# A change to a kernel

A Trainium2 kernel in raw Bass. Each change is traced through the code before it is run; then its result is given, and at the end why.

## The inputs

From the reference program:

~~~python
kernel_name = 'mk_adaln_d1_jaxref_r8_f7d8bc'
~~~

The reference program's inputs, by name, type and shape:

~~~text
L0_attn_x: float32 [16, 512, 128]
L0_attn_Win: float32 [128, 256]
L0_attn_bin_: float32 [256]
L0_attn_Bp: float32 [256, 16]
L0_attn_Cp: float32 [16, 256]
L0_attn_Dp: float32 [256]
L0_attn_Wout: float32 [256, 128]
L0_attn_bout: float32 [128]
L0_ffn_Wr: float32 [128, 8]
L0_ffn_br: float32 [8]
L0_ffn_W1: float32 [8, 128, 512]
L0_ffn_b1: float32 [8, 512]
L0_ffn_g1: float32 [8, 512]
L0_ffn_be1: float32 [8, 512]
L0_ffn_W2: float32 [8, 512, 128]
L0_ffn_b2: float32 [8, 128]
L0_ffn_g2: float32 [8, 128]
L0_ffn_be2: float32 [8, 128]
L0_c: float32 [16, 128]
L0_wmod: float32 [128, 768]
~~~

## The kernel

This version passes the check below. Parts that the changes do not touch are left out, as marked.

~~~python
from contextlib import ExitStack
import concourse.bass as bass
from concourse import mybir
def adaln_ssm_moe_kernel(nc, x_in, win_in, bin_in, bp_in, cp_in, dp_in, wout_in, bout_in, wr_in, br_in,
                         w1_in, b1_in, g1_in, be1_in, w2_in, b2_in, g2_in, be2_in, c_in, wmod_in, out):
    F32, F32R, BF16 = mybir.dt.float32, mybir.dt.float32r, mybir.dt.bfloat16
    I32, U32 = mybir.dt.int32, mybir.dt.uint32
    ALU = mybir.AluOpType
    ACT = mybir.ActivationFunctionType
    AX = mybir.AxisListType.X
    B, L, D = x_in.shape
    P = 128
    J = L // P
    T = B * L
    NT = T // P
    DI, NS = bp_in.shape
    CI = DI // P
    E, _, F = w1_in.shape
    CF = F // P
    TOPK = 2
    EPS = 1e-5
    DECAY = 0.9
    REGION = T + P
    EXPERT_TILES = TOPK * NT + E - 1
# ... lines 25 to 34 left out
    x_v = x_in.rearrange("b l d -> (b l) d").rearrange("(n p) d -> p n d", p=P)
# ... lines 36 to 42 left out
    with ExitStack() as ctx:
        def sb(name, shape, dt=F32):
            return ctx.enter_context(nc.sbuf_tensor(name, shape, dt))
        def sem(name):
            return ctx.enter_context(nc.semaphore(name))
        bank = [ctx.enter_context(nc.psum_tensor(f"bank{n}", [P, 512], F32)) for n in range(8)]
        X = sb("X", [P, NT, D])
        W1hi = sb("W1hi", [P, E, F], F32R)
        W1lo = sb("W1lo", [P, E, F], F32R)
        W2 = sb("W2", [P, E * CF, D])
# ... lines 53 to 62 left out
        wmod = sb("wmod", [P, 6 * D])
# ... lines 64 to 78 left out
        mod = sb("mod", [P, 5, B])
        mod_sign = sb("mod_sign", [P, B])
        mod_abs = sb("mod_abs", [P, B])
        ga_bout = sb("ga_bout", [P, B])
# ... lines 83 to 85 left out
        g1r = sb("g1r", [E * CF, P])
        be1r = sb("be1r", [E * CF, P])
        g1T = sb("g1T", [P, E * CF])
        be1_g1m = sb("be1_g1m", [P, E * CF, 2])
# ... lines 90 to 97 left out
        ident = sb("ident", [P, P])
        before = sb("before", [P, P], BF16)
# ... lines 100 to 110 left out
        n1 = [sb(f"n1_{q}", [P, J, D]) for q in range(2)]
        h1T = [sb(f"h1T_{q}", [P, L]) for q in range(2)]
        xi = [sb(f"xi_{q}", [P, CI, L]) for q in range(2)]
        scan = [sb(f"scan_{q}", [P, L]) for q in range(2)]
# ... lines 115 to 117 left out
        assert L == F
        mixT_both = sb("mixT_both", [P, 2, L])
        mixT = [mixT_both[:, q, :] for q in range(2)]
        st = [sb(f"st_{q}", [P, 2 * J, 6]) for q in range(2)]
        mv = [sb(f"mv_{q}", [P, 2 * J, 2]) for q in range(2)]
        ve = [sb(f"ve_{q}", [P, 2 * J]) for q in range(2)]
        sq = [sb(f"sq_{q}", [P, 2 * J]) for q in range(2)]
# ... lines 125 to 130 stand in the diff
        rows_ring = sb("rows_ring", [P, RING, J, ROW])
        rows = [rows_ring[:, k, :, :] for k in range(RING)]
        logit = [sb(f"logit_{q}", [P, J, E]) for q in range(2)]
# ... lines 134 to 139 left out
        slot = [sb(f"slot_{k}", [P, J, TOPK], I32) for k in range(RING)]
# ... lines 141 to 174 left out
        v0 = [wmod[:, n * D:(n + 1) * D] for n in range(2)]
# ... lines 176 to 179 left out
        vs = [wmod[:, (2 + n) * D:(3 + n) * D] for n in range(4)] + [sb(f"vs_{n}", [P, D])[:] for n in range(4, VS)]
        second_gains = [t[0:E, :] for t in vs[VS - 2:]]
        TARGETS = 32
        target = [sb(f"target_{n}", [P, 1], I32) for n in range(TARGETS)]
        gate = sb("gate", [P, TOPK, NT])
        COUNTS = slice(2 * J * E, 2 * J * E + E)
        y0g = n1
# ... lines 187 to 203 stand in the diff
        mix_flat = mixT_both[:].rearrange("p q l -> p (q l)")
        shift_rows = [shifts[:, n, :] for n in range(SLOTS)]
        shift_rows += [of[:, n * 3 * D:(n + 1) * 3 * D] for of in (xi_flat[1], mix_flat) for n in range(2)]
        shift_rows += [scan[0][:, 0:3 * D], scan[1][:, 0:3 * D], spare_gb[0][:, 0:3 * D], spare_gb[1][:, 0:3 * D].bitcast(F32)]
# ... lines 208 to 227 left out
        XL = B // 2
        x_loaded = [sem(f"x_loaded{n}") for n in range(XL)]
        small_loaded = sem("small_loaded")
        c_loaded, mod_loaded, first_x_loaded = sem("c_loaded"), sem("mod_loaded"), sem("first_x_loaded")
        b1_zeroed, b2_zeroed = sem("b1_zeroed"), sem("b2_zeroed")
        w1_loaded = [sem(f"w1_loaded{q}") for q in range(2)]
        w2_loaded, gains_loaded, second_gains_loaded, shifts_stored = (
            sem("w2_loaded"), sem("gains_loaded"), sem("second_gains_loaded"), sem("shifts_stored"))
# ... lines 236 to 240 left out
        dve_setup, act_setup, pe_setup = sem("dve_setup"), sem("act_setup"), sem("pe_setup")
        gb_stored, gb_loaded, b1_stored = sem("gb_stored"), sem("gb_loaded"), sem("b1_stored")
        (n1_ready, t1_done, h1T_ready, xi0_done, xi1_done, xi0_ready, xi1_ready, z_done,
         scan_ready, mix_ready, mix_done) = [sem(n) for n in (
# ... lines 245 to 252 left out
        mv_ready, ve_ready, guess_ready, nm_ready = [sem(n) for n in ("mv_ready", "ve_ready", "guess_ready", "nm_ready")]
        newton = [[sem(f"{what}{n}_ready") for what in ("sq", "hv", "rs")] for n in range(2)]
        cube_ready = sem("cube_ready")
        stats_ready, first_stats_ready, first_mv_ready = sem("stats_ready"), sem("first_stats_ready"), sem("first_mv_ready")
        rows_stored = [sem(f"rows_stored{k}") for k in range(RING)]
# ... lines 258 to 269 left out
        late_loaded = {b: sem(f"late_loaded{b}") for b in range(EARLY, B)}
# ... lines 271 to 280 left out
        def on(i, n):
            return not isinstance(i, int) or 0 <= i < n
        FIRST1, LAST1 = -2, B + 2
# ... lines 284 to 289 left out
        def stored(b, k):
            return (b - k) * (PER // RING)
        def norms(s):
            return slice(0 if on(s - 1, EXPERT_TILES) else 1, 2 if on(s - 4, EXPERT_TILES) else 1)
        def run(step, first):
            for s in range(first, LAST1 + 1):
                step(s, s % 2, s // 2, s % RING)
# ... lines 297 to 300 left out
            return ap.rearrange("p (o d) -> p o d", o=1)
        def tiles(b):
            return bass.ds(b * J, J)
# ... lines 304 to 312 stand in the diff
            sp.dma_start(cp[:], cp_in).then_inc(small_loaded, 16)
            sp.dma_start(bcol[:], bin_in.rearrange("(c p) -> p c", p=P), allow_slow_non_contiguous=True).then_inc(small_loaded, 16)
# ... lines 315 to 317 left out
            sp.dma_start(br[:], br_in.rearrange("(o e) -> o e", o=1).broadcast_to([P, E])).then_inc(small_loaded, 16)
            sp.dma_start(X[:, J:NX, :], x_v[:, J:NX, :]).then_inc(x_loaded[0], 16)
# ... lines 320 to 337 stand in the diff
            sp.dma_start(gates_d.rearrange("o (b d) -> (o b) d", b=B), gb_raw[:]).then_inc(gb_stored, 16)
            sp.wait_ge(sums_copied, 2)
# ... lines 340 to 361 left out
            for k in range(RING):
                sp.wait_ge(rows_stored[k], stored((ROUND1_BATCHES + RING - 1 - k) // RING * RING + k, k))
            def load_rows(i, n, start):
                sp.dma_start(hrow[n], rows_d[bass.ds(start, P), :]).then_inc(hrow_loaded[n], 16)
            SHIFT_LAG = SLOTS // 2
            def load_shifts(i):
# ... lines 368 to 372 left out
                sp.dma_start(shift_rows[ring(i)], shifts_d[bass.ds(e, 1), :].broadcast_to([P, 3 * D])).then_inc(shifts_loaded[pair(i)], 16)
# ... lines 374 to 387 left out
            for e in range(E):
                n = sp.value_load(cnt_i[0:1, GROUPS - 1, e:e + 1], min_val=0, max_val=T)
                sp.dma_start(rows_d[bass.ds(n + e * REGION, P), :], padding[:]).then_inc(padding_stored, 16)
# ... lines 391 to 407 left out
            def store_early(b):
                sp.wait_ge(early_out_ready, (b + 1) * J)
                sp.dma_start(out_v[:, tiles(b), :], X[:, tiles(b), :]).then_inc(out_stored, 16)
# ... lines 411 to 424 left out
            sp.wait_ge(early_sum_ready, (EARLY - 1) * J)
# ... lines 426 to 437 left out
            def store_late(b):
                sp.wait_ge(late_out_ready, b - EARLY + 1)
                sp.dma_start(out_v[:, tiles(b), :], X[:, tiles(b), :]).then_inc(out_stored, 16)
            def store_last(h):
                sp.wait_ge(last_out_ready, h + 1)
                half = slice(LAST * J + h * HALF, LAST * J + (h + 1) * HALF)
                sp.dma_start(out_v[:, half, :], X[:, half, :]).then_inc(out_stored, 16)
# ... lines 445 to 451 left out
        def _(pool):
# ... lines 453 to 459 left out
            for n in range(E // W1E):
# ... lines 461 to 467 left out
                for m in range(PIECES):
                    cut = slice(m * width, (m + 1) * width)
                    pool.wait_ge(w1hi_ready, n * PIECES + m + 1)
                    ins = nc.gpsimd.tensor_tensor(W1lo[:, part, cut], w1_raw[n % 2][:, :, cut], W1hi[:, part, cut], ALU.subtract)
# ... lines 472 to 485 left out
            def add_shift(i):
# ... lines 487 to 490 left out
                nc.gpsimd.tensor_tensor(wide(y[k]), wide(vs[i % VS]), wide(shift_rows[k][:, 2 * D:3 * D]), ALU.add).then_inc(y_ready, 1)
            def store_results(i):
                k = ring(i)
                pool.wait_ge(target_ready, i + 1)
                if i >= LAST_SHIFTED:
                    pool.wait_ge(last_y_ready, i + 1 - LAST_SHIFTED)
# ... lines 497 to 517 left out
            def early_gb_of(b, j):
                pool.wait_ge(early_sum_ready, b * J + j + 1)
                if b == 0 and j == 0:
                    pool.wait_ge(gb_loaded, 16)
                if b >= 2:
                    pool.wait_ge(early_out_ready, (b - 2) * J + j + 1)
                nc.gpsimd.tensor_tensor(early_gb[b % 2][:, j:j + 1, :], ysum[b % 2][:, j:j + 1, :], gb_rows[:, b:b + 1, :],
                                        ALU.mult).then_inc(early_gb_ready, 1)
            def early_out_of(b, j):
                x_part = X[:, b * J + j:b * J + j + 1, :]
                pool.wait_ge(early_gb_ready, b * J + j + 1)
                nc.gpsimd.tensor_tensor(x_part, x_part, early_gb[b % 2][:, j:j + 1, :], ALU.add).then_inc(early_out_ready, 1)
# ... lines 530 to 537 left out
            for i in range(BEHIND, LAST_SHIFTED):
                for b, j in pieces_at(i):
                    early_gb_of(b, j)
                for b, j in pieces_at(i - 1):
                    if b < EARLY - 1:
                        early_out_of(b, j)
                add_shift(i)
                if i == BEHIND:
                    store_results(i - 2)
# ... lines 547 to 554 stand in the diff
        def _(act):
            act.wait_ge(c_loaded, 16)
            nc.scalar.activation(c_act[:], c_sb[:], ACT.Silu).then_inc(act_setup, 1)
            act.wait_ge(dve_setup, SETUP_PADDING)
            for e in range(E):
                ins = nc.scalar.activation(b1_parts[:, e, :], padding[:, 0:1].broadcast_to([P, F]), ACT.Copy)
# ... lines 561 to 566 left out
            def normalise(b, dst, x_tiles, rs_, nm_, pieces):
                for j in pieces:
                    ins = nc.scalar.activation(dst[:, j:j + 1, :], X[:, bass.ds(b * J + j, 1), :], ACT.Identity,
                                               bias=nm_[:, x_tiles + j:x_tiles + j + 1],
# ... lines 571 to 580 stand in the diff
                    act.wait_ge(xi1_done, s + 1)
                    nc.scalar.activation(xi[q][:, 1, :], bank[2][:], ACT.Silu, bias=bcol[:, 1:2]).then_inc(xi1_ready, 1)
                if on(s - 2, B):
                    act.wait_ge(t2_done, s - 1)
                    nc.scalar.activation(h2T[q][:], bank[6][:], ACT.Identity, bias=mod[:, 3, bass.ds(s - 2, 1)],
# ... lines 586 to 603 stand in the diff
                    if on(s - 2 - RING, B):
# ... lines 605 to 610 stand in the diff
            def half_gates():
                act.wait_ge(lead_ready, 1)
                nc.scalar.activation(gate[:, 0, :], lead[:], ACT.Tanh, scale=0.5).then_inc(half_gate_ready, 1)
                nc.scalar.activation(root_of_eps[:], eps[:], ACT.Sqrt)
            def early_y0g(b, j):
# ... lines 616 to 621 left out
                nc.scalar.activation(y0g[b % 2][:, j, :], early01[b % 2][:, j, 0:D], ACT.Copy,
                                     scale=gate[:, 0, b * J + j:b * J + j + 1]).then_inc(early_y0g_ready, 1)
            def late_y0g(b, groups):
# ... lines 625 to 627 left out
                for j in groups:
                    nc.scalar.activation(y0g[b % 2][:, j, :], late01[b][:, j, 0:D], ACT.Copy,
                                         scale=gate[:, 0, b * J + j:b * J + j + 1]).then_inc(early_y0g_ready, 1)
            def expert_step(s, n):
# ... lines 632 to 648 left out
                if on(s - 6, LAST_SHIFTED):
# ... lines 650 to 653 left out
                    nc.scalar.activation(vs[(s - 6) % VS], vg[q][:], ACT.Copy, scale=rse[q][:, 1:2]).then_inc(vs_ready, 1)
                if on(s - 1, EXPERT_TILES) or on(s - 4, EXPERT_TILES):
                    both = norms(s)
                    act.wait_ge(mve_ready, s)
                    nc.scalar.activation(sde[q][:, both], mve[q][:, both, 1], ACT.Sqrt, bias=eps[:]).then_inc(sde_ready, 1)
# ... lines 659 to 665 left out
            def write_late(b):
                act.wait_ge(late_total_done, b - EARLY + 1)
                nc.scalar.activation(X[:, tiles(b), :], late_total[b], ACT.Copy).then_inc(late_out_ready, 1)
# ... lines 669 to 678 left out
        def _(dve):
            vec = nc.vector
            done = [0]
            def mark(ins):
                ins.then_inc(dve_setup, 1)
                done[0] += 1
# ... lines 685 to 702 left out
            dve.wait_ge(pe_setup, 1)
            mark(vec.tensor_copy(cT[:], bank[0][:, 0:B]))
            assert done[0] == SETUP_CT
            def first_mods():
                dve.wait_ge(pe_setup, 2)
# ... lines 708 to 711 left out
                mark(vec.tensor_scalar(mod[:, 4, :], m[:, 4, :], 1.0, None, ALU.add))
                assert done[0] == SETUP_MOD
                vec.tensor_scalar(mod_sign[:], m[:, 2, :], 0.0, 2.0, ALU.is_ge, ALU.mult)
                mark(vec.tensor_scalar(gb_sign[:], bank[4][0:B, D:2 * D], 0.0, 2.0, ALU.is_ge, ALU.mult))
                dve.wait_ge(dve_setup, 5)
                vec.tensor_scalar(mod_sign[:], mod_sign[:], -1.0, None, ALU.add)
                mark(vec.tensor_scalar(gb_sign[:], gb_sign[:], -1.0, None, ALU.add))
                dve.wait_ge(dve_setup, 6)
                vec.tensor_tensor(mod_abs[:], mod_sign[:], m[:, 2, :], ALU.mult)
                mark(vec.tensor_tensor(gb_abs[:], gb_sign[:], bank[4][0:B, D:2 * D], ALU.mult))
                dve.wait_ge(dve_setup, 7)
                vec.scalar_tensor_tensor(mod[:, 2, :], mod_abs[:], 0.25, mod_sign[:], ALU.max, ALU.mult)
                mark(vec.scalar_tensor_tensor(gb_raw[:], gb_abs[:], 0.25, gb_sign[:], ALU.max, ALU.mult))
# ... lines 725 to 733 stand in the diff
                assert done[0] == SETUP_END
            ticks = [0]
            def link(ins):
                ins.then_inc(table_step, 1)
                ticks[0] += 1
                dve.wait_ge(table_step, ticks[0])
            def spread_table(parts):
                ends_, past_, hop_, jump_ = [t[:, 0:parts] for t in (ends, past, hop, jump)]
                link(vec.tensor_tensor_scan(ends_, ones_e[:, 0:parts], nt_f[:, 0:parts], 0.0, ALU.mult, ALU.add))
                vec.tensor_scalar(past_, ends_, own_tile[:], None, ALU.is_le)
                link(vec.scalar_tensor_tensor(hop_, ends_, own_tile[:], jump_, ALU.is_le, ALU.mult))
                vec.tensor_reduce(own_e[:], past_, axis=AX, op=ALU.add)
# ... lines 746 to 752 left out
                vec.tensor_scalar(spread[:, 1, :], ident[:], own_row[:], None, ALU.mult).then_inc(spread_ready, 1)
# ... lines 754 to 777 left out
            def write_table(of, begin, end):
                tile_of, row_of = of[:, P:P + end - begin], of[:, 2 * P:2 * P + end - begin]
                vec.tensor_copy(tile_e[:, begin:end], tile_of)
                vec.tensor_scalar(experts[:, begin:end], tile_of, float(E - 1), None, ALU.min)
                vec.tensor_copy(tile_row[:, begin:end], row_of).then_inc(table_ready, 1)
            def first_stats(b, j):
                if j == 0:
                    dve.wait_ge(x_loaded[b * XL // B] if b else first_x_loaded, 16)
                ins = vec.bn_stats(st[b % 2][:, J + j, :], X[:, b * J + j:b * J + j + 1, :])
                if j == J - 1:
                    ins.then_inc(first_stats_ready, 1)
            def first_mv(b):
                dve.wait_ge(first_stats_ready, b + 1)
                dve.nop(nofuse=True)
# ... lines 792 to 797 stand in the diff
                    if n == 0:
                        dve.wait_ge(sums_loaded, 16)
                    ins = vec.scalar_tensor_tensor(W2[:, n:n + 1, :], W2[:, n:n + 1, :], g1T[:, n:n + 1],
                                                   means[:, n // CF:n // CF + 1, :], ALU.mult, ALU.subtract)
                    if m == W2_PIECES - 1 or n == E * CF - 1:
                        ins.then_inc(w2_ready, 1)
            def copy_sums(half):
# ... lines 805 to 807 left out
                vec.tensor_tensor(w2_sums[:, part, :], bank[4][0:2, :].rearrange("k (e d) -> k e d", d=D),
                                  b2_rows[:, part, :], ALU.add).then_inc(sums_copied, 1)
            def mixer_step(s, q, e, k):
# ... lines 811 to 822 stand in the diff
                    copy_sums(1)
                if on(c, B):
                    dve.wait_ge(logit_done, c + 1)
                    vec.tensor_tensor(logit[p][:], bank[7][:, 0:J * E].rearrange("p (j e) -> p j e", j=J),
                                      br[:].rearrange("p (o e) -> p o e", o=1).broadcast_to([P, J, E]),
                                      ALU.add).then_inc(logit_ready, 1)
# ... lines 829 to 844 left out
                if on(c, B):
# ... lines 846 to 854 left out
                    vec.tensor_tensor(hots[p][:, 0:J, :], hot[p][:, :, 0, :], hot[p][:, :, 1, :], ALU.add).then_inc(hots_ready, 1)
                if on(a, B):
                    xa = X[:, tiles(a), :]
                    dve.wait_ge(mix_done, s)
                    vec.tensor_tensor(xa, xa, bank[5][:].rearrange("p (j d) -> p j d", j=J), ALU.add).then_inc(x1_ready, 1)
                if on(c, B):
                    vec.tensor_copy(rows[k3][:, :, D + 1], besti[p][:, :, 0]).then_inc(ids_ready, 1)
                if on(a, B):
                    dve.wait_ge(x1_ready, s)
                    dve.nop(nofuse=True)
                    for j in range(J):
                        ins = vec.bn_stats(st[q][:, j, :], X[:, bass.ds(a * J + j, 1), :])
                    ins.then_inc(stats_ready, 1)
                if following:
                    first_stats(s + 3, 1)
                if on(a, B):
                    dve.wait_ge(stats_ready, s)
                    dve.nop(nofuse=True)
                    for j in range(J):
                        ins = vec.bn_aggr(mv[q][:, j, :], st[q][:, j, :])
                    ins.then_inc(mv_ready, 1)
# ... lines 876 to 899 stand in the diff
                    if on(a, B):
                        dve.wait_ge(mv_ready, s)
                    if on(b, B):
                        dve.wait_ge(first_mv_ready, b + 1)
                    vec.tensor_scalar(ve[q][:, both], mv[q][:, both, 1], EPS, None, ALU.add).then_inc(ve_ready, 1)
# ... lines 905 to 911 stand in the diff
                        dve.wait_ge(n2_ready, s - 2)
                    vec.tensor_scalar(rs[q][:, both].bitcast(I32), ve[q][:, both].bitcast(I32), -0.5, float(0x5F3759DF),
                                      ALU.mult, ALU.add).then_inc(guess_ready, 1)
                if following:
                    first_stats(s + 3, 3)
# ... lines 917 to 929 left out
                if following:
                    first_mv(s + 3)
                refine(0)
                if on(c, B):
                    with nc.allow_low_precision(reason="a whole number up to 64"):
                        vec.tensor_reduce(hots[q][:, J, :], hots[p][:].rearrange("p j e -> p e j"), axis=AX,
                                          op=ALU.add).then_inc(carry_ready, 1)
                square(1)
                if on(c, B):
                    dve.wait_ge(placed_ready, c + 1)
                    with nc.allow_low_precision(reason="one whole number below 2**24 and zeros"):
                        vec.tensor_reduce(slot[k3][:], placed[p][:], axis=AX, op=ALU.add).then_inc(slot_ready, 1)
                times_v(1)
# ... lines 943 to 957 stand in the diff
            dve.wait_ge(dve_setup, SETUP_GB)
            dve.wait_ge(small_loaded, 16 * 9)
            vec.tensor_scalar(ga_bout[:], mod[:, 2, :], boutc[:], None, ALU.mult)
            dve.wait_ge(pe_setup, 3)
            mark(vec.tensor_tensor(cpT[:], bank[3][:, 0:CI * NS].rearrange("p (c s) -> p c s", c=CI), bp[:], ALU.mult))
            dve.wait_ge(dve_setup, SETUP_GB + 1)
            mark(vec.tensor_reduce(ccol[:], cpT[:], axis=AX, op=ALU.add))
            dve.wait_ge(dve_setup, SETUP_GB + 2)
            vec.tensor_scalar(fcol[:], dcol[:], -DECAY, None, ALU.mult)
            mark(vec.tensor_tensor(ecol[:], ccol[:], dcol[:], ALU.add))
            dve.wait_ge(dve_setup, SETUP_GB + 3)
            for ch in range(CI):
                vec.tensor_scalar(wz[:, ch, :], wout[:, ch, :], ecol[:, ch:ch + 1], None, ALU.mult)
                ins = vec.tensor_scalar(wv[:, ch, :], wout[:, ch, :], fcol[:, ch:ch + 1], None, ALU.mult)
# ... lines 972 to 981 stand in the diff
            def target_of(i, n):
                dve.wait_ge(hrow_loaded[n], (i + SLOTS - n) * (16 // SLOTS))
                if i >= TARGETS:
                    dve.wait_ge(results_stored[pair(i - TARGETS)], 16 * pair_uses(i - TARGETS))
                vec.scalar_tensor_tensor(target[i % TARGETS][:], hrow[n][:, D + 1:D + 2], tile_e[:, i:i + 1],
                                         hrow[n][:, D:D + 1], ALU.not_equal, ALU.add).then_inc(target_ready, 1)
            def last_y(i, p):
# ... lines 989 to 992 left out
                vec.scalar_tensor_tensor(wide(y[k]), wide(vg[p][:]), rse[p][:, 1:2], wide(shift_rows[k][:, 2 * D:3 * D]),
                                         ALU.mult, ALU.add).then_inc(last_y_ready, 1)
            def expert_step(s, n):
                q, p = n % 2, 1 - n % 2
                if on(s - 3, EXPERT_TILES):
# ... lines 998 to 1001 left out
                    vec.scalar_tensor_tensor(wide(v0[p]), wide(bank[4 + p][:, 0:D]), rse[q][:, 0:1],
                                             wide(shift_rows[k3][:, 0:D]), ALU.mult, ALU.add).then_inc(v0_ready, 1)
# ... lines 1004 to 1009 left out
                if on(s - 5, EXPERT_TILES):
                    vec.scalar_tensor_tensor(wide(vg[p][:]), wide(v[p][:]), mve[p][:, 1, 0:1], wide(shift_rows[ring(s - 5)][:, D:2 * D]),
                                             ALU.subtract, ALU.mult).then_inc(vg_ready, 1)
                    if s - 5 >= LAST_SHIFTED:
                        last_y(s - 5, p)
                if on(s + 1, EXPERT_TILES):
                    dve.wait_ge(h3hi_ready, s + 2)
                    vec.tensor_tensor(h3lo[p][:], bank[6 + p][:, 0:P], h3hi[p][:], ALU.subtract).then_inc(h3lo_ready, 1)
# ... lines 1018 to 1051 left out
            def all_gates():
                dve.wait_ge(half_gate_ready, 1)
                vec.tensor_scalar(gate[:, 1, :], gate[:, 0, :], -0.5, 0.5, ALU.mult, ALU.add)
                vec.tensor_scalar(gate[:, 0, :], gate[:, 0, :], 0.5, 0.5, ALU.mult, ALU.add).then_inc(gates_ready, 1)
            def early_sum(b, j):
# ... lines 1057 to 1059 left out
                ins = vec.scalar_tensor_tensor(ysum[b % 2][:, j, :], early01[b % 2][:, j, D:2 * D],
                                               gate[:, 1, b * J + j:b * J + j + 1], y0g[b % 2][:, j, :], ALU.mult, ALU.add)
                ins.then_inc(early_sum_ready, 1)
            def late_sum(b, groups):
                for j in groups:
# ... lines 1065 to 1067 left out
                    if j == 0 and b - 2 >= EARLY:
                        dve.wait_ge(late_gb_ready, b - 1 - EARLY)
                    ins = vec.scalar_tensor_tensor(ysum[b % 2][:, j, :], late01[b][:, j, D:2 * D],
# ... lines 1071 to 1076 left out
            def late_gb_of(b):
# ... lines 1078 to 1080 left out
                if b == 13:
                    dve.wait_ge(early_out_ready, (EARLY - 1) * J)
# ... lines 1083 to 1090 left out
            dve.wait_ge(early_out_ready, EARLY * J)
            for h in range(2):
                part = slice(h * HALF, (h + 1) * HALF)
                x_part = X[:, LAST * J + h * HALF:LAST * J + (h + 1) * HALF, :]
# ... lines 1095 to 1099 left out
                vec.tensor_tensor(x_part, x_part, late_gb[LAST][:, part, :], ALU.add).then_inc(last_out_ready, 1)
        @block.tensor
        def _(pe):
            mm, tr = nc.tensor.matmul, nc.tensor.transpose
# ... lines 1104 to 1122 stand in the diff
                    pe.wait_ge(w2_loaded, 16)
                if e == E // 2:
                    pe.wait_ge(sums_copied, 1)
                for ch in range(CF):
                    ins = mm(bank[4][0:2, e * D % 512:e * D % 512 + D], be1_g1m[:, e * CF + ch, :],
                             W2[:, e * CF + ch, :], start=(ch == 0), stop=(ch == CF - 1))
                if e % (E // 2) == E // 2 - 1:
                    ins.then_inc(sums_done, 1)
            def transpose_batch(to, of):
                for j in range(J):
                    ins = tr(bank[to][:, j * P:(j + 1) * P], of(j), ident[:])
                return ins
            def mixer_step(s, q, e, k):
                p = 1 - q
                if on(s, B):
                    pe.wait_ge(h1T_ready, s + 1)
                    mm(bank[1][:], win[:, 0:P], h1T[q][:], start=True, stop=True).then_inc(xi0_done, 1)
                    mm(bank[2][:], win[:, P:2 * P], h1T[q][:], start=True, stop=True).then_inc(xi1_done, 1)
                if on(s - 1, B):
                    pe.wait_ge(mix_ready, s)
                    transpose_batch(5, lambda j: mixT[p][:, j * P:(j + 1) * P]).then_inc(mix_done, 1)
                if on(s - 2, B):
                    pe.wait_ge(n2_ready, s - 1)
                    if on(s - 3, B):
                        pe.wait_ge(rows_ready, s - 2)
                    transpose_batch(6, lambda j: n2[q][:, j, :]).then_inc(t2_done, 1)
                if on(s - 3, B):
# ... lines 1150 to 1154 left out
                    if isinstance(s, int) and s - 3 == ROUND1_BATCHES + 1:
                        pe.wait_ge(spread_ready, 1)
                        mm(bank[7][:, P:3 * P], onesf[:], spread[:].rearrange("p t i -> p (t i)"), start=True, stop=True).then_inc(spread_done, 1)
# ... lines 1158 to 1168 left out
                if on(s, B):
# ... lines 1170 to 1173 left out
                    mm(bank[3][:, 1:L], wv[:, 0, :], xi[q][:, 0, 0:L - 1], start=False, stop=False)
                    mm(bank[3][:, 1:L], wv[:, 1, :], xi[q][:, 1, 0:L - 1], start=False, stop=True).then_inc(z_done, 1)
                if on(s + 1, B):
                    pe.wait_ge(n1_ready, s + 2)
                    transpose_batch(0, lambda j: n1[p][:, j, :]).then_inc(t1_done, 1)
                if on(s - 2, B):
# ... lines 1180 to 1182 left out
                    for j in range(J):
                        ins = mm(bank[7][:, j * E:(j + 1) * E], h2T[q][:, j * P:(j + 1) * P], wr[:], start=True, stop=True)
                    ins.then_inc(logit_done, 1)
# ... lines 1186 to 1191 stand in the diff
            pe.wait_ge(carry_ready, B)
            pe.wait_ge(x1_ready, B)
            mm(bank[5][:, 0:E], ones[:], hots[B % 2][:, J, :], start=True, stop=True).then_inc(count_done, 1)
# ... lines 1195 to 1201 left out
            def load_expert(i):
                _, values = nc.values_load_multi_w_load_instructions(
# ... lines 1204 to 1206 left out
            def expert_step(s, n):
                q, p = n % 2, 1 - n % 2
                if on(s + 1, EXPERT_TILES):
                    row_slot = (n + 1) % SLOTS
                    pe.wait_ge(hrow_loaded[row_slot], (s + 1 + SLOTS - row_slot) * (16 // SLOTS))
                    tr(bank[6 + p][:, 0:P], hrow[row_slot][:, 0:D], ident[:]).then_inc(t3_done, 1)
                if on(s, EXPERT_TILES):
# ... lines 1214 to 1221 left out
                    mm(h, h3lo[q][:], W1hi[:, bass.ds(e, 1), :], start=False, stop=True).then_inc(h_done, 1)
# ... lines 1223 to 1239 left out
                if isinstance(s, int) and s == 1:
                    pe.wait_ge(spread_ready, 2)
                    mm(bank[5][:, P:3 * P], onesf[:], spread[:].rearrange("p t i -> p (t i)"), start=True, stop=True).then_inc(spread_done, 1)
# ... lines 1243 to 1249 left out
            for b in range(EARLY, LAST):
                pe.wait_ge(late_gb_ready, b - EARLY + 1)
                mm(late_total[b], ident[:], late_gb[b], start=False, stop=True).then_inc(late_total_done, 1)
# ... lines 1253 to 1271 left out
~~~

## The check

Each version is built for the chip and then run in the instruction-level simulator with its race detector on. The run must end, and the outputs must be finite and agree with the reference within bounds. A version can fail by a data race, a semaphore race, a deadlock, NaN or inf, wrong values, a read of memory that it has not written, or a refusal by the build. The simulator fills memory that was never written with NaN and refuses most reads of bytes that still belong to an earlier tile.

## Change 1, to the kernel above

~~~diff
--- before.py
+++ after.py
@@ -125,6 +125,7 @@
         hv = [sb(f"hv_{q}", [P, 2 * J]) for q in range(2)]
         rs = [sb(f"rs_{q}", [P, 2 * J]) for q in range(2)]
         nm = [sb(f"nm_{q}", [P, 2 * J]) for q in range(2)]
+        ve12, sq12, hv12, rs12, nm12 = [sb(f"{name}_12", [P, 2, J]) for name in ("ve", "sq", "hv", "rs", "nm")]
         n2 = [sb(f"n2_{q}", [P, J, D]) for q in range(2)]
         h2T = [sb(f"h2T_{q}", [P, L]) for q in range(2)]
         RING = 4
@@ -187,17 +188,17 @@
         ysum = n2
         EARLY_TURN = 6
         EARLY = EXPERT_TILES // 8 + 1 - EARLY_TURN
-        FIRST_COMBINED, LAST_COMBINED = 52, EXPERT_TILES - 3
+        FIRST_COMBINED = 50
         LAST = B - 1
         HALF = J // 2
         LAST_SHIFTED = EXPERT_TILES - 5
         def tiles_for(b):
             return GROUP_ENDS[[b < end for end in GROUP_ENDS].index(True)] * J * TOPK + E - 1
         def piece_tile(b, j):
-            return FIRST_COMBINED + (b * J + j) * (LAST_COMBINED - FIRST_COMBINED) // (EARLY * J - 1)
+            return FIRST_COMBINED + 2 * (b * J + j)
         def pieces_at(i):
             return [(b, j) for b in range(EARLY) for j in range(J) if piece_tile(b, j) == i]
-        assert all(tiles_for(b) + 13 <= piece_tile(b, 0) for b in range(EARLY))
+        assert all(tiles_for(b) + 11 <= piece_tile(b, 0) for b in range(EARLY))
         WIDE_UNTIL = 32
         xi_flat = [t[:].rearrange("p c l -> p (c l)") for t in xi]
         y += [xi_flat[0][:, n * D:(n + 1) * D] for n in range(RESULTS)]
@@ -304,9 +305,9 @@
         @block.sync
         def _(sp):
             sp.dma_start(c_sb[:], c_in).then_inc(c_loaded, 16)
-            sp.dma_start(wmod[:], wmod_in).then_inc(mod_loaded, 16)
             NX = NT // XL
             sp.dma_start(X[:, 0:J, :], x_v[:, 0:J, :]).then_inc(first_x_loaded, 16)
+            sp.dma_start(wmod[:], wmod_in).then_inc(mod_loaded, 16)
             sp.dma_start(win[:], win_in).then_inc(small_loaded, 16)
             sp.dma_start(wout[:], wout_in.rearrange("(c p) d -> p c d", p=P)).then_inc(small_loaded, 16)
             sp.dma_start(bp[:], bp_in.rearrange("(c p) s -> p c s", p=P)).then_inc(small_loaded, 16)
@@ -320,18 +321,22 @@
             sp.dma_start(g1r[:], g1_in.rearrange("e (c p) -> (e c) p", p=P)).then_inc(gains_loaded, 16)
             sp.dma_start(be1r[:], be1_in.rearrange("e (c p) -> (e c) p", p=P)).then_inc(gains_loaded, 16)
             sp.dma_start(b1f[:], b1_in).then_inc(gains_loaded, 16)
-            sp.dma_start(X[:, NX:2 * NX, :], x_v[:, NX:2 * NX, :]).then_inc(x_loaded[1], 16)
-            sp.dma_start(W2[:], w2_in.rearrange("e (c p) d -> p (e c) d", p=P)).then_inc(w2_loaded, 16)
+            def load_x(n):
+                sp.dma_start(X[:, n * NX:(n + 1) * NX, :], x_v[:, n * NX:(n + 1) * NX, :]).then_inc(x_loaded[n], 16)
             def load_w1(n):
                 if n >= 2:
                     sp.wait_ge(w1lo_ready, n - 1)
                 sp.dma_start(w1_raw[n % 2], w1_in[n * W1E:(n + 1) * W1E].rearrange("e p f -> p e f")).then_inc(w1_loaded[n % 2], 16)
+            load_x(1)
+            load_x(2)
             load_w1(0)
             load_w1(1)
+            load_x(3)
+            sp.dma_start(W2[:], w2_in.rearrange("e (c p) d -> p (e c) d", p=P)).then_inc(w2_loaded, 16)
             sp.wait_ge(b2_zeroed, 1)
             sp.dma_start(b2_rows[0:1, :, :], b2_in.rearrange("(o e) d -> o e d", o=1)).then_inc(b2_loaded, 16)
-            for n in range(2, XL):
-                sp.dma_start(X[:, n * NX:(n + 1) * NX, :], x_v[:, n * NX:(n + 1) * NX, :]).then_inc(x_loaded[n], 16)
+            for n in range(4, XL):
+                load_x(n)
             for n in range(2, E // W1E):
                 load_w1(n)
             sp.wait_ge(dve_setup, SETUP_GB)
@@ -547,8 +552,8 @@
                 store_results(i - 1)
             for i in range(LAST_SHIFTED - 1, EXPERT_TILES):
                 store_results(i)
-                if i < LAST_SHIFTED + 1:
-                    early_gb_of(EARLY - 1, i - LAST_SHIFTED + 3)
+                if LAST_SHIFTED <= i < LAST_SHIFTED + J:
+                    early_gb_of(EARLY - 1, i - LAST_SHIFTED)
             for j in range(J):
                 early_out_of(EARLY - 1, j)
         @block.scalar
@@ -571,10 +576,6 @@
                                                scale=rs_[:, x_tiles + j:x_tiles + j + 1])
                 return ins
             def mixer_step(s, q, e, k):
-                if on(s - 1, B):
-                    act.wait_ge(scan_ready, s)
-                    nc.scalar.activation(mixT[1 - q][:], scan[1 - q][:], ACT.Identity, bias=ga_bout[:, bass.ds(s - 1, 1)],
-                                         scale=mod[:, 2, bass.ds(s - 1, 1)]).then_inc(mix_ready, 1)
                 if on(s, B):
                     act.wait_ge(xi0_done, s + 1)
                     nc.scalar.activation(xi[q][:, 0, :], bank[1][:], ACT.Silu, bias=bcol[:, 0:1]).then_inc(xi0_ready, 1)
@@ -586,18 +587,19 @@
                                          scale=mod[:, 4, bass.ds(s - 2, 1)]).then_inc(h2T_ready, 1)
                 if on(s + 1, B):
                     act.wait_ge(nm_ready, s + 2)
-                    normalise(s + 1, n1[1 - q], J, rs[1 - q], nm[1 - q], range(J)).then_inc(n1_ready, 1)
+                    if s in (0, 1):
+                        normalise(s + 1, n1[1 - q], 0, rs12[:, s, :], nm12[:, s, :], range(J)).then_inc(n1_ready, 1)
+                    else:
+                        normalise(s + 1, n1[1 - q], J, rs[1 - q], nm[1 - q], range(J)).then_inc(n1_ready, 1)
                 if isinstance(s, int) and s == -1:
                     act.wait_ge(dve_setup, SETUP_MOD)
-                if on(s - 1, B):
-                    act.wait_ge(nm_ready, s + 3)
-                    normalise(s - 1, n2[1 - q], 0, rs[q], nm[q], range(J // 2))
                 if on(s + 1, B):
                     act.wait_ge(t1_done, s + 2)
                     nc.scalar.activation(h1T[1 - q][:], bank[0][:], ACT.Identity, bias=mod[:, 0, bass.ds(s + 1, 1)],
                                          scale=mod[:, 1, bass.ds(s + 1, 1)]).then_inc(h1T_ready, 1)
                 if on(s - 1, B):
-                    normalise(s - 1, n2[1 - q], 0, rs[q], nm[q], range(J // 2, J)).then_inc(n2_ready, 1)
+                    act.wait_ge(nm_ready, s + 3)
+                    normalise(s - 1, n2[1 - q], 0, rs[q], nm[q], range(J // 2))
                 if on(s - 2, B):
                     act.wait_ge(back_done, s - 1)
                     k2 = (k - 2) % RING
@@ -605,6 +607,12 @@
                         act.wait_ge(rows_stored[k2], stored(s - 2, k2))
                     nc.scalar.activation(rows[k2][:, :, 0:D], bank[6][:].rearrange("p (j d) -> p j d", j=J),
                                          ACT.Copy).then_inc(rows_ready, 1)
+                if on(s, B):
+                    act.wait_ge(scan_ready, s + 1)
+                    nc.scalar.activation(mixT[q][:], scan[q][:], ACT.Identity, bias=ga_bout[:, bass.ds(s, 1)],
+                                         scale=mod[:, 2, bass.ds(s, 1)]).then_inc(mix_ready, 1)
+                if on(s - 1, B):
+                    normalise(s - 1, n2[1 - q], 0, rs[q], nm[q], range(J // 2, J)).then_inc(n2_ready, 1)
                 if isinstance(s, int) and s == -1:
                     split_b1()
             run(mixer_step, FIRST1)
@@ -725,9 +733,9 @@
                 assert done[0] == SETUP_GB
             def gains_setup():
                 dve.wait_ge(pe_setup, 4)
-                vec.tensor_copy(g1T[:], bank[5][:, 0:E * CF])
-                vec.tensor_scalar(be1_g1m[:, :, 1], bank[5][:, 0:E * CF], 1.0 / F, None, ALU.mult)
-                mark(vec.tensor_copy(be1_g1m[:, :, 0], bank[5][:, E * CF:2 * E * CF]))
+                vec.tensor_copy(g1T[:], bank[7][:, 0:E * CF])
+                vec.tensor_scalar(be1_g1m[:, :, 1], bank[7][:, 0:E * CF], 1.0 / F, None, ALU.mult)
+                mark(vec.tensor_copy(be1_g1m[:, :, 0], bank[7][:, E * CF:2 * E * CF]))
                 assert done[0] == SETUP_SUMS
                 dve.wait_ge(act_setup, 2)
                 mark(vec.tensor_tensor(b1lo[:], b1f[:], b1hi[:], ALU.subtract))
@@ -792,6 +800,26 @@
                 for j in range(J, 2 * J):
                     ins = vec.bn_aggr(mv[b % 2][:, j, :], st[b % 2][:, j, :])
                 ins.then_inc(first_mv_ready, 1)
+            def first_norm(b):
+                for j in range(J):
+                    first_stats(b, j)
+                first_mv(b)
+            def roots_of_1_and_2():
+                for n in range(2):
+                    dve.wait_ge(first_mv_ready, n + 2)
+                    ins = vec.tensor_scalar(ve12[:, n, :], mv[1 - n][:, J:2 * J, 1], EPS, None, ALU.add)
+                link(ins)
+                link(vec.tensor_scalar(rs12[:].bitcast(I32), ve12[:].bitcast(I32), -0.5, float(0x5F3759DF), ALU.mult, ALU.add))
+                link(vec.tensor_tensor(sq12[:], rs12[:], rs12[:], ALU.mult))
+                link(vec.scalar_tensor_tensor(hv12[:], sq12[:], 1.0, ve12[:], ALU.mult, ALU.mult))
+                link(vec.scalar_tensor_tensor(sq12[:], hv12[:], 10.0 / 3.0, hv12[:], ALU.subtract, ALU.mult))
+                link(vec.scalar_tensor_tensor(rs12[:], sq12[:], 5.0, rs12[:], ALU.add, ALU.mult))
+                link(vec.tensor_tensor(sq12[:], rs12[:], rs12[:], ALU.mult))
+                link(vec.scalar_tensor_tensor(hv12[:], sq12[:], -0.5 * 0.375 ** 3, ve12[:], ALU.mult, ALU.mult))
+                link(vec.scalar_tensor_tensor(rs12[:], hv12[:], 1.5 * 0.375, rs12[:], ALU.add, ALU.mult))
+                for n in range(2):
+                    vec.scalar_tensor_tensor(nm12[:, n, :], mv[1 - n][:, J:2 * J, 0], -1.0, rs12[:, n, :], ALU.mult,
+                                             ALU.mult).then_inc(nm_ready, 1)
             def scale_w2(s, m):
                 n = (s - W2_FROM) * W2_PIECES + m
                 if 0 <= n < E * CF:
@@ -811,12 +839,16 @@
                 p = 1 - q
                 both = slice(0 if on(s - 1, B) else J, 2 * J if on(s + 2, B) else J)
                 a, b, c = s - 1, s + 2, s - 3
-                following = on(s + 3, B) and s >= 0
+                following = on(s + 3, B) and s >= 1
+                root = s + 1 if s >= 1 else 1
                 k3 = (k - 3) % RING
                 any_norm = on(a, B) or on(b, B)
                 if on(a, B):
                     dve.wait_ge(z_done, s)
                     vec.tensor_tensor_scan(scan[p][:], decay[:], bank[3][:], 0.0, ALU.mult, ALU.add).then_inc(scan_ready, 1)
+                if s == 1:
+                    first_norm(3)
+                    gains_setup()
                 if s == SUMS_FROM + E // 2:
                     copy_sums(0)
                 if s == SUMS_FROM + E:
@@ -876,24 +908,24 @@
                 scale_w2(s, 2)
                 def square(n):
                     if any_norm:
-                        dve.wait_ge(newton[0][2] if n else guess_ready, s + 3)
+                        dve.wait_ge(newton[0][2] if n else guess_ready, root)
                         vec.tensor_tensor(sq[q][:, both], rs[q][:, both], rs[q][:, both], ALU.mult).then_inc(newton[n][0], 1)
                 def times_v(n):
                     if any_norm:
-                        dve.wait_ge(newton[n][0], s + 3)
+                        dve.wait_ge(newton[n][0], root)
                         vec.scalar_tensor_tensor(hv[q][:, both], sq[q][:, both], -0.5 * 0.375 ** 3 if n else 1.0, ve[q][:, both],
                                                  ALU.mult, ALU.mult).then_inc(newton[n][1], 1)
                 def cube():
                     if any_norm:
-                        dve.wait_ge(newton[0][1], s + 3)
+                        dve.wait_ge(newton[0][1], root)
                         vec.scalar_tensor_tensor(sq[q][:, both], hv[q][:, both], 10.0 / 3.0, hv[q][:, both], ALU.subtract,
                                                  ALU.mult).then_inc(cube_ready, 1)
                 def refine(n):
                     if any_norm:
                         if n:
-                            dve.wait_ge(newton[1][1], s + 3)
+                            dve.wait_ge(newton[1][1], root)
                         else:
-                            dve.wait_ge(cube_ready, s + 3)
+                            dve.wait_ge(cube_ready, root)
                         vec.scalar_tensor_tensor(rs[q][:, both], hv[q][:, both] if n else sq[q][:, both], 1.5 * 0.375 if n else 5.0,
                                                  rs[q][:, both], ALU.add, ALU.mult).then_inc(newton[n][2], 1)
                 if any_norm:
@@ -905,7 +937,7 @@
                 if following:
                     first_stats(s + 3, 2)
                 if any_norm:
-                    dve.wait_ge(ve_ready, s + 3)
+                    dve.wait_ge(ve_ready, root)
                     if on(s, B):
                         dve.wait_ge(n1_ready, s + 1)
                     if on(s - 3, B):
@@ -943,15 +975,11 @@
                 scale_w2(s, 4)
                 refine(1)
                 if any_norm:
-                    dve.wait_ge(newton[1][2], s + 3)
+                    dve.wait_ge(newton[1][2], root)
                     vec.scalar_tensor_tensor(nm[q][:, both], mv[q][:, both, 0], -1.0, rs[q][:, both], ALU.mult,
                                              ALU.mult).then_inc(nm_ready, 1)
                 if c == ROUND1_BATCHES:
                     round1_table()
-            def first_norm(b):
-                for j in range(J):
-                    first_stats(b, j)
-                first_mv(b)
             first_norm(0)
             mixer_step(FIRST1, 0, FIRST1 // 2, FIRST1 % RING)
             first_mods()
@@ -972,10 +1000,9 @@
             mark(ins)
             assert done[0] == SETUP_MIX
             first_norm(1)
-            mixer_step(FIRST1 + 1, 1, (FIRST1 + 1) // 2, (FIRST1 + 1) % RING)
-            gains_setup()
             first_norm(2)
-            run(mixer_step, FIRST1 + 2)
+            roots_of_1_and_2()
+            run(mixer_step, 1)
             dve.wait_ge(best_ready, B)
             vec.tensor_tensor(lead[:], best[:, :, 0], best[:, :, 1], ALU.subtract).then_inc(lead_ready, 1)
             dve.wait_ge(table_ready, 1)
@@ -1104,19 +1131,25 @@
             pe.wait_ge(dve_setup, SETUP_PADDING)
             pe.wait_ge(act_setup, 1)
             tr(bank[0][:, 0:B], c_act[:], ident[0:B, 0:B]).then_inc(pe_setup, 1)
+            def keep_busy(times):
+                for _ in range(times):
+                    mm(bank[6][:, 0:P], ident[:], ident[:], start=True, stop=True)
+            keep_busy(6)
             pe.wait_ge(dve_setup, SETUP_CT)
             pe.wait_ge(mod_loaded, 16)
             for n in range(5):
                 mm(bank[4][:, n * B:(n + 1) * B], wmod[:, n * D:(n + 1) * D], cT[:], start=True, stop=True)
             mm(bank[4][0:B, D:2 * D], cT[:], wmod[:, 5 * D:6 * D], start=True, stop=True).then_inc(pe_setup, 1)
+            keep_busy(3)
             pe.wait_ge(small_loaded, 16 * 9)
             for ch in range(CI):
                 ins = tr(bank[3][:, ch * NS:(ch + 1) * NS], cp[:, ch * P:(ch + 1) * P], ident[0:NS, 0:NS])
             ins.then_inc(pe_setup, 1)
+            keep_busy(3)
             def gains():
                 pe.wait_ge(gains_loaded, 48)
-                tr(bank[5][:, 0:E * CF], g1r[:], ident[0:E * CF, 0:E * CF])
-                tr(bank[5][:, E * CF:2 * E * CF], be1r[:], ident[0:E * CF, 0:E * CF]).then_inc(pe_setup, 1)
+                tr(bank[7][:, 0:E * CF], g1r[:], ident[0:E * CF, 0:E * CF])
+                tr(bank[7][:, E * CF:2 * E * CF], be1r[:], ident[0:E * CF, 0:E * CF]).then_inc(pe_setup, 1)
             def sums_of(e):
                 if e == 0:
                     pe.wait_ge(dve_setup, SETUP_SUMS)
@@ -1186,6 +1219,7 @@
                     transpose_batch(6, lambda j: h2T[q][:, j * P:(j + 1) * P]).then_inc(back_done, 1)
                 if isinstance(s, int) and s == -1:
                     gains()
+                    keep_busy(3)
                 if on(s - SUMS_FROM, E):
                     sums_of(s - SUMS_FROM)
             run(mixer_step, FIRST1)
~~~

### Trace

1. Hunks in order.
 - New SBUF tensors `ve12, sq12, hv12, rs12, nm12`, each [P, 2, J].
 - `FIRST_COMBINED`, `piece_tile` and the assertion margin: the schedule of early pieces in the expert phase.
 - SP: `wmod` after the first X; `load_x(1..3)`, W1, W2 and the later X loads reordered.
 - Pool: tail loop `early_gb_of(EARLY - 1, ...)`.
 - ACT: the mix moves from step s (batch s-1) to the end of step s (batch s); n1 for s in (0, 1) reads `rs12`/`nm12`; n2 halves move.
 - DVE: gains read bank[7]; `roots_of_1_and_2` added; `root` replaces `s + 3`; `gains_setup` and `first_norm(3)` go into step 1; steps -1 and 0 are dropped.
 - PE: `keep_busy` into bank[6]; gains transposes into bank[7].

2. Sizes. Late batch 13, eight banks of E·CF gains and the old tail (`i - LAST_SHIFTED + 3`) suit B=16, J=4, E=8: EXPERT_TILES=135, EARLY=11, LAST_SHIFTED=130. Old piece tiles for n=40..43 were 126, 128, 130, 132, which agrees with two pieces being left to the old tail. The new tensors cost 160 bytes a partition, which is small growth.

3. Pieces: is any done twice or never? New tile is 50+2n. n=39 falls at 128 and its `early_out_of` at i=129, the last trip of `range(BEHIND, LAST_SHIFTED)`. n=40..43 fall at 130..136, outside that loop; the new tail takes i=130..133, giving j=0..3. Each piece is done once. The old assertion bounds tiles_for(b) by 39+floor(80n/43); the new one by 39+2n, which is never smaller, so it holds for every b whatever GROUP_ENDS is.

4. Can the pool tail deadlock? `early_gb_of(10, 3)` waits for early_sum_ready 44 before `store_results(134)`. The DVE, ACT and loader calls that place pieces are left out, so whether their loops reach tile 136 is not visible. The printed DVE body has work for s-5 up to 134, that is s up to 139, which exceeds 136. Nothing printed fails here.

5. SP. `load_x(1)`, (2), (3) and 4..7 load each X part once on its own semaphore; `first_stats` waits `x_loaded[b * XL // B]`: batches 2 and 3 wait part 1, batch 4 part 2. All sit before `wait_ge(w1lo_ready, ...)` for n>=2. The one earlier wait, b2_zeroed, already stood before parts 2 and up. `wmod` keeps mod_loaded. Closed by those waits.

6. DVE counters. Step -2 gives ve_ready, guess_ready and the Newton semaphores 1, with root 1. `run(mixer_step, 1)` gives 2 in step 1, and root = s+1 = 2; at s=8 it is 9; at s=16 it is 17, matching 1+16. nm_ready: step -2 makes 1, the two `nm12` instructions make 2 and 3, step 1 makes 4, so step s makes s+3. At s=16 the count is 19, which is what ACT waits for.

7. Does n1 read the right roots? ACT s=-1 reads rs[0] at nm_ready 1 (step -2, q=0). s=0 waits 2 and reads `rs12[:, 0, :]`, from mv[1], batch 1. s=1 waits 3 and reads slot 1, from mv[0], batch 2. s=2 waits 4 and reads rs[1], written by DVE step 1 with b=3. Right.

8. `roots_of_1_and_2` same-engine hazards. The Trainium skill says a DVE read-after-write needs a semaphore. Every result that DVE reads again is followed by `link`, which increments table_step and waits; the first `ve12` write is covered because the second, later on the FIFO queue, carries the increment. The formulas equal `square`, `times_v`, `cube`, `refine`. `ticks` is a running count, so later links still match. All bytes of `ve12` are written by n=0 and 1 before use.

9. Statistics of batch 3. Old step 0 did them; now step 1 runs `first_norm(3)` before the wait for first_mv_ready 4. `first_mv(3)` overwrites mv[1] upper, whose last reader is the n=0 nm12 instruction; its wait for first_stats_ready 4, raised by a later DVE instruction, covers that read. Then `following` at s=1 does batch 4 into mv[0] upper, read for batch 2 earlier and covered in the same way by the wait for first_stats_ready 5. Ready counts run 1,2,3,4,5 in order.

10. Buffer reuse of rs/nm. Step 1 writes rs[1] after n1_ready 2; step 2 writes rs[0] after n1_ready 3, past batch 0's n1. The lower halves are guarded by n2_ready s-2: batch s-3 read the same q. Closed.

11. ACT mix: is there a cycle? ACT step s waits scan_ready s+1, from DVE step s+1's first instruction, which waits z_done s+1 from PE step s. That needs xi of ACT step s, issued earlier. DVE must finish step s, which waits mix_done s: PE step s, from mix_ready s, ACT step s-1. PE step s also waits n2_ready s-1 and rows_ready s-2, both ACT step s-1. back_done comes from PE step s after h2T and n1, both earlier in ACT step s. No cycle. Last: ACT s=15 waits scan_ready 16, made by DVE step 16.

12. mixT and bank[5] reuse. ACT writes mixT[q] after nm_ready s+3, and DVE reached that only after mix_done s, so batch s-2's transposes are finished. PE rewrites bank[5] at step s after mix_ready s, after DVE step s-1's add from bank[5]. At s=0 `ga_bout` and mod row 2 precede scan_ready on the DVE queue. Closed.

13. Gains in bank[7]: why not a collision? DVE reads them in step 1 after pe_setup 4 (PE s=-1). PE's mix transpose at s=1 goes to bank[5], so the old bank would now collide. The next printed write to bank[7] is PE s=2 logits, whose waits are left out, but PE s=2 has already waited n2_ready 1, from ACT after nm_ready 4, at the end of DVE step 1, after the gains reads. Closed by `pe.wait_ge(n2_ready, s - 1)`.

14. Setup counts. The marks keep their order, so the SETUP assertions hold. `gains_setup` waits act_setup 2 from `split_b1` at ACT s=-1, before any need of DVE step 1. Who waits SETUP_SUMS? PE `sums_of(0)` at SUMS_FROM. SUMS_FROM=0 would still proceed, since z_done 1 comes earlier in PE step 0; an earlier value or a hidden early wait for SETUP_END is not visible.

15. `keep_busy`. It writes 128 columns of bank[6] from fp32 `ident`, already used by the preceding transpose after its waits. Nobody reads bank[6] before PE s=2 rewrites it with transposes, and the Trainium skill says matmuls complete in program order. No semaphore is touched, so pe_setup still counts 4.

16. Weighing. No printed line fails. The riskiest new access is DVE's late read of the gains in bank[7], closed by the n2_ready chain; the residual risk is hidden step constants and hidden piece placement ending in a hang. The forecast is a pass.

Verdict before the run: it passes the check (chance of passing: 82 in 100).

### Result

The version passed the check.

## Why change 1 passed

A near version failed with a data race:

~~~text
PsumBankConflict: PSUM bank conflict (core 0): PE WRITE(bank5) and the earlier DVE READ(bank5) both use PSUM bank 5, partitions 0-31, and nothing orders them: the earlier instruction is DVE instruction #95 and engine PE is only synchronized with DVE instructions through #84.
Prior Instruction I-8876 : DVE TensorCopy out=[dt.float32@be1_g1m_set:[[64, 128], [2, 32]]] in=[dt.float32@bank5_set+32:[[512, 128], [1, 32]]]  update:S[dve_setup]++1
[cut]
~~~

From that version to this one:

~~~diff
--- before.py
+++ after.py
@@ -734,7 +734,7 @@
             def gains_setup():
                 dve.wait_ge(pe_setup, 4)
-                vec.tensor_copy(g1T[:], bank[5][:, 0:E * CF])
-                vec.tensor_scalar(be1_g1m[:, :, 1], bank[5][:, 0:E * CF], 1.0 / F, None, ALU.mult)
-                mark(vec.tensor_copy(be1_g1m[:, :, 0], bank[5][:, E * CF:2 * E * CF]))
+                vec.tensor_copy(g1T[:], bank[7][:, 0:E * CF])
+                vec.tensor_scalar(be1_g1m[:, :, 1], bank[7][:, 0:E * CF], 1.0 / F, None, ALU.mult)
+                mark(vec.tensor_copy(be1_g1m[:, :, 0], bank[7][:, E * CF:2 * E * CF]))
                 assert done[0] == SETUP_SUMS
                 dve.wait_ge(act_setup, 2)
@@ -1149,6 +1149,6 @@
             def gains():
                 pe.wait_ge(gains_loaded, 48)
-                tr(bank[5][:, 0:E * CF], g1r[:], ident[0:E * CF, 0:E * CF])
-                tr(bank[5][:, E * CF:2 * E * CF], be1r[:], ident[0:E * CF, 0:E * CF]).then_inc(pe_setup, 1)
+                tr(bank[7][:, 0:E * CF], g1r[:], ident[0:E * CF, 0:E * CF])
+                tr(bank[7][:, E * CF:2 * E * CF], be1r[:], ident[0:E * CF, 0:E * CF]).then_inc(pe_setup, 1)
             def sums_of(e):
                 if e == 0:
~~~

The easiest place to break is `gains_setup()`, now called inside DVE step 1, after the scan whose `scan_ready` increment releases the next mix. ACT step 0 waits for that increment and writes `mixT`. PE at s=1 waits `mix_ready` 1 and transposes into bank 5. That chain reaches DVE only up to the scan, while the gains reads come later.

In the near version those reads were on bank[5]. The message names exactly this: PE WRITE(bank5) against DVE #95, the `be1_g1m[:, :, 0]` copy, with PE synchronized only through #84 (likely the scan).

The kernel before the change read bank[5] too, but called `gains_setup()` before DVE step 0, so the reads preceded that scan.

With bank[7], the next printed PE write is the logits at s=2. PE has then passed `pe.wait_ge(n2_ready, s - 1)`. ACT raises n2_ready 1 only after `act.wait_ge(nm_ready, s + 3)`, which is nm_ready 4, and DVE raises that at the end of step 1, behind the gains reads.

The deciding rule is bank ordering: accesses by two engines to one PSUM bank must be ordered. The message shows the check enforcing it, and the PSUM page of the Trainium skill states it by bank and quadrant.

The trace in hindsight. The forecast was right. Step 13 decided it: it predicts that "the old bank would now collide" and closes bank[7] through the n2_ready chain; the near run confirms the collision.

Step 2 is false at "eight banks of E·CF gains": the two transposes take 2·E·CF = 64 columns of one bank, E·CF being 32 in the message. Its B, J and E follow from the printed input shapes. The other recounted numbers hold: 135, 11, 130, the piece tiles, and the semaphore counts in steps 6 and 7.

Steps 4 and 14 left doubts resting on left-out lines: pieces up to tile 136, SUMS_FROM and an early wait for SETUP_END. The pass settles them for the simulator. No run on the chip is shown.

To carry over. When a setup read of a PSUM bank moves later on its engine, find the next write to that bank by another engine and check that its wait chain reaches past the moved read, not just to an earlier instruction of the same step.
